# A change to a kernel

A Trainium2 kernel in Tile for eight cores. Each change is traced through the code before it is run; then its result is given, and at the end why.

## The inputs

From the reference program:

~~~python
kernel_name = 'mk_prb_d1_jaxref_r4_c24616'
~~~

The reference program's inputs, by name, type and shape, before any split over the cores:

~~~text
L0_attn_x: bfloat16 [4, 2048, 512]
L0_attn_mu_r: bfloat16 [512]
L0_attn_mu_k: bfloat16 [512]
L0_attn_mu_v: bfloat16 [512]
L0_attn_wkv_w: bfloat16 [512]
L0_attn_wkv_u: bfloat16 [512]
L0_attn_Wr: bfloat16 [512, 512]
L0_attn_Wk: bfloat16 [512, 512]
L0_attn_Wv: bfloat16 [512, 512]
L0_attn_Wo: bfloat16 [512, 512]
L0_ffn_W1: bfloat16 [2048, 512]
L0_ffn_W2: bfloat16 [512, 2048]
L0_ffn_W3: bfloat16 [2048, 512]
~~~

## The kernel

This version passes the check below.

~~~python
import numpy as np
import concourse.bass as bass
from concourse import mybir
from concourse.replica_groups import get_cc_xor_peer_info
F32 = mybir.dt.float32
BF = mybir.dt.bfloat16
AF = mybir.ActivationFunctionType
ALU = mybir.AluOpType
AX = mybir.AxisListType
ET = mybir.EngineType
T = 1024
HT = 512
GROUPS = [list(range(8))]
def input_shard_spec():
    return {
        "L0_attn_x": (("core_a", "core_b"), None, None),
        "L0_ffn_W2": (("core_a", "core_b", "hbm"), None),
    }
def _hadamard(n):
    h = np.array([[1.0]])
    while h.shape[0] < n:
        h = np.block([[h, h], [h, -h]])
    return h
def kernel(tc, ins, outs):
    import ml_dtypes
    nc = tc.nc
    V, S, G, PE = nc.vector, nc.scalar, nc.gpsimd, nc.tensor
    out = outs[0][:, :, :].flatten_outer_dims()
    x = ins["L0_attn_x"][:, :, :].flatten_outer_dims()
    pid = nc.partition_id()
    half = pid % 2
    bf = ml_dtypes.bfloat16
    ident_d = nc.inline_tensor(np.eye(128).astype(bf), name="ident_c")
    had_d = nc.inline_tensor(_hadamard(128).astype(bf), name="had_c")
    mask_d = nc.inline_tensor(np.array([[i % 2] for i in range(8)], np.float32), name="mask_c")
    fix = tc.sbuf_pool(name="fix", bufs=1)
    psum = tc.psum_pool(name="ps", bufs=1)
    with fix as fp, psum as pp, tc.manual_schedule(engines={ET.Activation, ET.DVE, ET.PE, ET.Pool}):
        def bank(name, shape=None, dt=F32):
            return pp.tile(shape or [128, 512], dt, name=name, tag="ps", bufs=6)
        def obank(name):
            return pp.tile([128, 512], F32, name=name, tag="o", bufs=2)
        w1t = fp.tile([128, 4, 2048], BF, name="w1t")
        w3t = fp.tile([128, 4, 2048], BF, name="w3t")
        w2all = fp.tile([128, 8, 1024], BF, name="w2all")
        wot = fp.tile([128, 4, 512], BF, name="wot")
        xa = fp.tile([128, 4, T], BF, name="xa")
        kf = fp.tile([128, 4, T], F32, name="kf")
        vb = fp.tile([128, 4, T], BF, name="vb")
        rs = fp.tile([128, 4, T], BF, name="rs")
        ident = fp.tile([128, 128], BF, name="ident")
        st = fp.tile([128, 12], F32, name="st")
        stall = fp.tile([128, 9, 12], F32, name="stall")
        init = fp.tile([128, 12], F32, name="init")
        wv_ = fp.tile([128, 4], BF, name="wv_")
        uv_ = fp.tile([128, 4], BF, name="uv_")
        weff = fp.tile([128, 4], F32, name="weff")
        uh = fp.tile([128, 4], F32, name="uh")
        nweff = fp.tile([128, 4], F32, name="nweff")
        mixr = [fp.tile([128, 2 * (T + 2)], BF, name=f"mixr{h}") for h in range(2)]
        wrt = fp.tile([128, 4, 512], BF, name="wrt")
        hid = {}
        pend = []
        bg = []
        def flush():
            while pend:
                pend.pop(0)()
        credit = [0.0]
        def fill(budget):
            credit[0] += budget
            while bg and credit[0] >= bg[0][0] / 2:
                c, f = bg.pop(0)
                f()
                credit[0] -= c
            if not bg:
                credit[0] = 0.0
        def mm(b, w, hf, i):
            for c in range(4):
                PE.matmul(b[:], w[:, c, i * 128 : (i + 1) * 128], xa[:, c, hf * HT : (hf + 1) * HT], start=c == 0, stop=c == 3)
        def silu(g):
            sg = fp.tile([128, HT], BF, name="sg", tag="sg", bufs=3)
            S.activation(out=sg[:], in_=g[:], func=AF.Silu)
            return sg
        def mul(hf, i, sg, u, pool):
            h = (pool or fp).tile([128, HT], BF, name="hid", tag=f"hid{hf}", bufs=16)
            V.tensor_tensor(out=h[:], in0=sg[:], in1=u[:], op=ALU.mult)
            hid[hf, i] = h
        def up(hf, i, pool=None, banks=bank):
            g, u = banks("g"), banks("u")
            mm(g, w1t, hf, i)
            mm(u, w3t, hf, i)
            sg = silu(g)
            flush()
            pend.append(lambda: mul(hf, i, sg, u, pool))
        S.preload_act_table_set("natural_log_exp_and_others")
        V.memset(stall[:, 0, 0:4], -1e38)
        V.memset(stall[:, 0, 4:8], 1.0)
        V.memset(stall[:, 0, 8:12], 0.0)
        p1 = tc.sbuf_pool(name="p1", bufs=1)
        with p1 as p:
            xt = p.tile([128, 8, 512], BF, name="xt")
            wtile = p.tile([128, 512], BF, name="wtile")
            G.memset(wtile[:], 1.0)
            xprev = p.tile([1, 512], BF, name="xprev")
            mask = p.tile([1, 1], F32, name="mask")
            had = p.tile([128, 128], BF, name="had")
            iota = p.tile([128, T], F32, name="iota")
            wkt = p.tile([128, 4, 512], BF, name="wkt")
            wvt = p.tile([128, 4, 512], BF, name="wvt")
            w2s = p.tile([128, 16, 64], BF, name="w2s")
            w2raw = p.tile([128, 16, 64], BF, name="w2raw")
            mus = p.tile([128, 3, 4], BF, name="mus")
            muf = p.tile([128, 3, 4], F32, name="muf")
            base = half * T
            def load_x(c, eng):
                eng.dma_start(
                    out=xt[:, 2 * c : 2 * c + 2, :],
                    in_=x[bass.ds(base + c * 256, 256), :].rearrange("(n p) f -> p n f", p=128),
                )
            load_x(0, nc.sync)
            load_x(1, S)
            S.dma_start(out=ident[:], in_=ident_d[:, :])
            S.dma_start(out=wv_[:], in_=ins["L0_attn_wkv_w"][:].rearrange("(k p) -> p k", p=128))
            G.dma_start(out=xprev[:], in_=x[bass.ds(half * (T - 1), 1), :])
            G.dma_start(out=mask[:], in_=mask_d[bass.ds(pid, 1), :])
            load_x(2, S)
            for m, nm in enumerate(("L0_attn_mu_k", "L0_attn_mu_v", "L0_attn_mu_r")):
                G.dma_start(out=mus[:, m, :], in_=ins[nm][:].rearrange("(k p) -> p k", p=128))
            def load_ffn(c, a=0, b=512):
                sl = slice(c * 512 + a, c * 512 + b)
                nc.sync.dma_start_transpose(out=w1t[:, :, sl], in_=ins["L0_ffn_W1"][sl, :])
                nc.sync.dma_start_transpose(out=w3t[:, :, sl], in_=ins["L0_ffn_W3"][sl, :])
            load_ffn(0, 0, 256)
            load_x(3, nc.sync)
            load_ffn(0, 256, 512)
            nc.sync.dma_start_transpose(out=wkt[:], in_=ins["L0_attn_Wk"][:, :])
            nc.sync.dma_start_transpose(out=w2raw[:], in_=ins["L0_ffn_W2"][:, :])
            nc.sync.dma_start_transpose(out=wvt[:], in_=ins["L0_attn_Wv"][:, :])
            G.dma_start(out=had[:], in_=had_d[:, :])
            G.dma_start(out=uv_[:], in_=ins["L0_attn_wkv_u"][:].rearrange("(k p) -> p k", p=128))
            for c in range(1, 4):
                load_ffn(c)
            nc.sync.dma_start_transpose(out=wrt[:], in_=ins["L0_attn_Wr"][:, :])
            nc.sync.dma_start_transpose(out=wot[:], in_=ins["L0_attn_Wo"][:, :])
            stt = p.tile([128, 8, 6], F32, name="stt")
            mv = p.tile([128, 8, 2], F32, name="mv")
            rstd = p.tile([128, 8], F32, name="rstd")
            xb = p.tile([128, 4, T + 2], BF, name="xb")
            mhalf = p.tile([128, 2], F32, name="mhalf")
            G.memset(mhalf[:], -0.5)
            G.iota(iota[:], pattern=[[-1, T]], base=T - 1, channel_multiplier=0, allow_small_or_imprecise_dtypes=True)
            pts = {}
            epst = p.tile([128, 1], F32, name="epst")
            V.memset(epst[:], 1e-5)
            def rsqrt_act(o_, v_, eps):
                S.activation(out=o_, in_=v_, func=AF.Ln, bias=eps)
                S.activation(out=o_, in_=o_, func=AF.Exp, scale=-0.5)
            def ln_stat(g):
                s2 = slice(2 * g, 2 * g + 2)
                for n in range(2 * g, 2 * g + 2):
                    V.bn_stats(out=stt[:, n, :], in_=xt[:, n, :])
                for n in range(2 * g, 2 * g + 2):
                    V.bn_aggr(out=mv[:, n, :], in_=stt[:, n, :])
                if g < 2:
                    rsqrt_act(rstd[:, s2], mv[:, s2, 1], epst[:])
                else:
                    G.tensor_scalar(out=rstd[:, s2], in0=mv[:, s2, 1], scalar1=1e-5, scalar2=None, op0=ALU.add)
                    G.tensor_tensor(out=rstd[:, s2], in0=rstd[:, s2], in1=mhalf[:], op=ALU.pow)
            def ln_norm(g):
                for n in range(2 * g, 2 * g + 2):
                    V.tensor_scalar(out=xt[:, n, :], in0=xt[:, n, :], scalar1=mv[:, n, 0:1], scalar2=rstd[:, n : n + 1], op0=ALU.subtract, op1=ALU.mult)
            def ln_tp(g):
                pt = obank("pt")[:].bitcast(BF).rearrange("p (c t) -> p c t", c=4)
                for m in range(2):
                    for c in range(4):
                        PE.transpose(pt[:, c, m * 128 : (m + 1) * 128], xt[:, 2 * g + m, c * 128 : (c + 1) * 128], ident[:])
                S.copy(out=xa[:, :, g * 256 : (g + 1) * 256], in_=pt[:])
                pts[g] = pt
            def shift(g):
                w_ = 256 if g < 3 else 255
                V.tensor_copy(out=xb[:, :, g * 256 + 1 : g * 256 + 1 + w_], in_=pts[g][:, :, 0:w_])
            sp_ = p.tile([1, 6], F32, name="sp_")
            mp_ = p.tile([1, 2], F32, name="mp_")
            rp_ = p.tile([1, 1], F32, name="rp_")
            xnp = p.tile([1, 512], BF, name="xnp")
            zt = [p.tile([128, T], F32, name=f"z{j}") for j in range(4)]
            wb = obank("warm")
            def warm(k):
                for _ in range(k):
                    PE.matmul(wb[:], wtile[:, 0:128], wtile[:], start=True, stop=True)
            def t_stat(n):
                V.bn_stats(out=stt[:, n, :], in_=xt[:, n, :])
                V.bn_aggr(out=mv[:, n, :], in_=stt[:, n, :])
                rsqrt_act(rstd[:, n : n + 1], mv[:, n, 1:2], epst[:])
            def t_norm(n):
                V.tensor_scalar(out=xt[:, n, :], in0=xt[:, n, :], scalar1=mv[:, n, 0:1], scalar2=rstd[:, n : n + 1], op0=ALU.subtract, op1=ALU.mult)
            def t_tp(n):
                pt = (obank if n < 2 else bank)("pt")[:, 0:256].bitcast(BF).rearrange("p (c t) -> p c t", c=4)
                for c in range(4):
                    PE.transpose(pt[:, c, :], xt[:, n, c * 128 : (c + 1) * 128], ident[:])
                pts[n] = pt
            def t_evac(n):
                S.copy(out=xa[:, :, n * 128 : (n + 1) * 128], in_=pts[n][:])
            def t_shift(n):
                V.tensor_copy(out=xb[:, :, n * 128 + 1 : n * 128 + 129], in_=pts[n][:])
            def mmt(b, w, i, t0, t1):
                for c in range(4):
                    PE.matmul(b[:, t0:t1], w[:, c, i * 128 : (i + 1) * 128], xa[:, c, t0:t1], start=c == 0, stop=c == 3)
            warm(18)
            t_stat(0)
            t_stat(1)
            S.activation(out=weff[:], in_=wv_[:], func=AF.Exp)
            t_norm(0)
            t_tp(0)
            t_stat(2)
            t_evac(0)
            t_norm(1)
            t_tp(1)
            t_stat(3)
            t_evac(1)
            gs = [bank("g") for _ in range(2)]
            us = [bank("u") for _ in range(2)]
            t_norm(2)
            mmt(gs[0], w1t, 0, 0, 128)
            mmt(gs[1], w1t, 1, 0, 128)
            t_tp(2)
            t_evac(2)
            t_norm(3)
            mmt(gs[0], w1t, 0, 128, 256)
            mmt(gs[1], w1t, 1, 128, 256)
            t_tp(3)
            t_evac(3)
            S.preload_act_table_set("silu_and_others")
            V.bn_stats(out=sp_[:], in_=xprev[:])
            V.bn_aggr(out=mp_[:], in_=sp_[:])
            G.tensor_scalar(out=rp_[:], in0=mp_[:, 1:2], scalar1=1e-5, scalar2=None, op0=ALU.add)
            G.tensor_tensor(out=rp_[:], in0=rp_[:], in1=mhalf[0:1, 0:1], op=ALU.pow)
            G.tensor_tensor(out=rp_[:], in0=rp_[:], in1=mask[:], op=ALU.mult)
            for n in range(3):
                t_shift(n)
            V.tensor_copy(out=muf[:], in_=mus[:])
            V.tensor_scalar(out=weff[:], in0=weff[:], scalar1=-1.0, scalar2=None, op0=ALU.mult)
            V.tensor_scalar(out=nweff[:], in0=weff[:], scalar1=-1.0, scalar2=None, op0=ALU.mult)
            V.tensor_scalar(out=xnp[:], in0=xprev[:], scalar1=mp_[:, 0:1], scalar2=rp_[:, 0:1], op0=ALU.subtract, op1=ALU.mult)
            t_shift(3)
            mmt(us[0], w3t, 0, 0, 256)
            mmt(us[1], w3t, 1, 0, 256)
            mmt(gs[0], w1t, 0, 256, 512)
            mmt(gs[1], w1t, 1, 256, 512)
            pv = obank("pv")
            pvb = pv[:, 0:4].bitcast(BF)
            for c in range(4):
                PE.transpose(pvb[:, 2 * c : 2 * c + 1], xnp[0:1, c * 128 : (c + 1) * 128], ident[0:1, 0:1])
            V.tensor_copy(out=xb[:, :, 0:1], in_=pvb.rearrange("p (c t) -> p c t", t=2)[:, :, 0:1])
            G.tensor_scalar(out=zt[2][:], in0=iota[:], scalar1=weff[:, 2:3], scalar2=None, op0=ALU.mult)
            dd = [p.tile([128, 4, HT], BF, name=f"dd{h}") for h in range(2)]
            def diff(hf):
                sl = slice(hf * HT, (hf + 1) * HT)
                V.tensor_tensor(out=dd[hf][:], in0=xa[:, :, sl], in1=xb[:, :, sl], op=ALU.subtract)
            def mix_mul(m, hf, eng, dst=None):
                t = dst if dst is not None else p.tile([128, 4, HT], BF, name="mixt", tag="mixt", bufs=3)
                for c in range(4):
                    if eng is S:
                        S.activation(out=t[:, c, :], in_=dd[hf][:, c, :], func=AF.Copy, scale=muf[:, m, c : c + 1])
                    else:
                        eng.tensor_scalar(out=t[:, c, :], in0=dd[hf][:, c, :], scalar1=muf[:, m, c : c + 1], scalar2=None, op0=ALU.mult)
                return t
            def mix_add(t, hf, eng):
                eng.tensor_tensor(out=t[:], in0=t[:], in1=xb[:, :, hf * HT : (hf + 1) * HT], op=ALU.add)
            def proj(t, w, dst, hf):
                for j in range(4):
                    b = bank("pb")
                    for c in range(4):
                        PE.matmul(b[:], w[:, c, j * 128 : (j + 1) * 128], t[:, c, :], start=c == 0, stop=c == 3)
                    S.copy(out=dst[:, j, hf * HT : (hf + 1) * HT], in_=b[:])
            nmx = p.tile([128, 4], F32, name="nmx")
            nm2 = p.tile([128, 8], F32, name="nm2")
            et = [xt[:, 2 * j : 2 * j + 2, :].rearrange("p n f -> p (n f)") for j in range(4)]
            def zadd(j, hf):
                sl = slice(hf * HT, (hf + 1) * HT)
                if j < 2:
                    V.scalar_tensor_tensor(out=zt[j][:, sl], in0=iota[:, sl], scalar=weff[:, j : j + 1], in1=kf[:, j, sl], op0=ALU.mult, op1=ALU.add)
                else:
                    G.tensor_tensor(out=zt[j][:, sl], in0=zt[j][:, sl], in1=kf[:, j, sl], op=ALU.add)
            def zred(j, hf):
                sl = slice(hf * HT, (hf + 1) * HT)
                V.tensor_reduce(out=nm2[:, 2 * j + hf : 2 * j + hf + 1], in_=zt[j][:, sl], axis=AX.X, op=ALU.max, negate=True)
            mr = [m_[:, 0:2048].rearrange("p (c t) -> p c t", c=4) for m_ in mixr]
            mmt(us[0], w3t, 0, 256, 512)
            mmt(us[1], w3t, 1, 256, 512)
            diff(0)
            mk0 = mix_mul(0, 0, V)
            mix_add(mk0, 0, V)
            for i in range(2):
                sg = silu(gs[i])
                pend.append(lambda i=i, sg=sg: mul(0, i, sg, us[i], None))
            g2, u2 = bank("g"), bank("u")
            mm(g2, w1t, 0, 2)
            mm(u2, w3t, 0, 2)
            mv0 = mix_mul(1, 0, S)
            sg2 = silu(g2)
            flush()
            pend.append(lambda: mul(0, 2, sg2, u2, None))
            ln_stat(2)
            ln_stat(3)
            flush()
            ln_norm(2)
            ln_norm(3)
            G.tensor_scalar(out=zt[3][:], in0=iota[:], scalar1=weff[:, 3:4], scalar2=None, op0=ALU.mult)
            proj(mk0, wkt, kf, 0)
            ln_tp(2)
            ln_tp(3)
            mix_add(mv0, 0, V)
            shift(2)
            shift(3)
            ta = p.tile([128, 16, 64], F32, name="ta")
            tb = p.tile([128, 16, 64], F32, name="tb")
            for q in range(2):
                b = bank("wb")
                PE.matmul(b[:], had[:], w2raw[:, 8 * q : 8 * q + 8, :].rearrange("p a d -> p (a d)"), start=True, stop=True)
                S.activation(out=ta[:, 8 * q : 8 * q + 8, :].rearrange("p a d -> p (a d)"), in_=b[:], func=AF.Copy, scale=float(1.0 / np.sqrt(2048.0)))
            bfly = []
            src, dst = ta, tb
            for lv, h in enumerate((1, 2, 4, 8)):
                d_ = w2s if lv == 3 else dst
                sv = src[:].rearrange("p (g z h) d -> p g z (h d)", z=2, h=h)
                dv = d_[:].rearrange("p (g z h) d -> p g z (h d)", z=2, h=h)
                for o_, op in ((0, ALU.add), (1, ALU.subtract)):
                    bfly.append((dv[:, :, o_, :], sv[:, :, 0, :], sv[:, :, 1, :], op))
                src, dst = d_, src
            def butterfly(k):
                for _ in range(k):
                    o_, a_, b_, op = bfly.pop(0)
                    G.tensor_tensor(out=o_, in0=a_, in1=b_, op=op)
            for j in (2, 3):
                zadd(j, 0)
            butterfly(4)
            diff(1)
            mk1 = mix_mul(0, 1, V)
            mix_add(mk1, 1, V)
            mv1 = mix_mul(1, 1, S)
            proj(mv0, wvt, vb, 0)
            mix_add(mv1, 1, V)
            proj(mk1, wkt, kf, 1)
            for j in (0, 1):
                zadd(j, 0)
                zred(j, 0)
            S.preload_act_table_set("exp_and_others")
            proj(mv1, wvt, vb, 1)
            for j in (2, 3):
                zadd(j, 1)
            butterfly(4)
            for j in range(4):
                if j < 2:
                    zadd(j, 1)
                else:
                    zred(j, 0)
                zred(j, 1)
                V.tensor_tensor(out=nmx[:, j : j + 1], in0=nm2[:, 2 * j : 2 * j + 1], in1=nm2[:, 2 * j + 1 : 2 * j + 2], op=ALU.min)
                S.activation(out=et[j], in_=zt[j][:], func=AF.Exp, bias=nmx[:, j : j + 1], accum_out=st[:, 4 + j : 5 + j])
            mix_mul(2, 0, V, mr[0])
            V.tensor_scalar(out=st[:, 0:4], in0=nmx[:], scalar1=-1.0, scalar2=None, op0=ALU.mult)
            mix_add(mr[0], 0, G)
            for j in range(4):
                V.scalar_tensor_tensor(out=et[j], in0=et[j], scalar=1.0, in1=vb[:, j, :], op0=ALU.mult, op1=ALU.mult, accum_out=st[:, 8 + j : 9 + j])
            S.preload_act_table_set("silu_and_others")
            up(0, 3)
            up(0, 4)
            mix_mul(2, 1, V, mr[1])
            mix_add(mr[1], 1, V)
            flush()
            up(0, 5, banks=obank)
            V.tensor_scalar(out=uh[:], in0=uv_[:], scalar1=0.5, scalar2=None, op0=ALU.mult)
        with tc.collective(replica_groups=GROUPS, shared_outs=[stall[:]], sems=1) as cc:
            inc = cc.remote_dma_broadcast_einops(stall[:, 1:9, :], st[:], remote_sem=cc.sems[0], repeat="R p f -> S p R f")
            cc.wait_inc(cc.sems[0], inc, acquire=[stall[:]])
        with tc.collective(replica_groups=GROUPS, shared_outs=[w2all[:]], sems=1) as cc:
            inc = cc.remote_dma_broadcast_einops(w2all[:], w2s[:].rearrange("p a d -> p (a d)"), remote_sem=cc.sems[0], repeat="R p f -> S p R f")
            cc.wait_inc(cc.sems[0], inc, acquire=[w2all[:]])
        slot = half * pid
        p2 = tc.sbuf_pool(name="p2", bufs=1, reuse_waits="tile")
        with p2 as p:
            w2v = w2all[:].rearrange("p r (a d) -> p r a d", d=64)
            PT = [p.tile([128, T + 1], F32, name=f"P{j}") for j in range(4)]
            AT = [p.tile([128, T], F32, name=f"A{j}") for j in range(4)]
            EB = [p.tile([128, T], BF, name=f"E{j}") for j in range(4)]
            AA = [mixr[j // 2][:, (j % 2) * (T + 2) : (j % 2) * (T + 2) + T + 1] for j in range(4)]
            xr = p.tile([128, 8, 512], BF, name="xr")
            o1 = [p.tile([128, 512], F32, name=f"o1_{n}") for n in range(4)]
            def upq(q, i):
                b = bank("gu")
                t0 = HT + q * 256
                for k, w in enumerate((w1t, w3t)):
                    for c in range(4):
                        PE.matmul(b[:, k * 256 : (k + 1) * 256], w[:, c, i * 128 : (i + 1) * 128], xa[:, c, t0 : t0 + 256], start=c == 0, stop=c == 3)
                sg = fp.tile([128, HT], BF, name="sg", tag="sg", bufs=3)
                S.activation(out=sg[:, 0:256], in_=b[:, 0:256], func=AF.Silu)
                flush()
                def mulq():
                    h = p.tile([128, 256], BF, name="hidq", tag="hidq", bufs=32)
                    V.tensor_tensor(out=h[:], in0=sg[:, 0:256], in1=b[:, 256:512], op=ALU.mult)
                    hid[q + 1, i] = h
                pend.append(mulq)
            def ffn_mm(o, n, stop, c0=0, c1=512):
                hf, q = (0, n) if n < 4 else ((n - 2) // 2, n % 2)
                for i in range(16):
                    PE.matmul(o[:, c0:c1], hid[hf, i][:, q * 128 : (q + 1) * 128], w2v[:, c0 // 64 : c1 // 64, i, :], start=i == 0, stop=stop and i == 15)
            def wo_mm(o, n, start, c0=0, c1=512):
                for j in range(4):
                    PE.matmul(o[:, c0:c1], rs[:, j, n * 128 : (n + 1) * 128], wot[:, j, c0:c1], start=start and j == 0, stop=j == 3)
            gath = [nc.dram_tensor(f"gath{n}", [7, 128, 512 if n < 6 else 256], BF) for n in range(10)]
            def down0(n):
                o = bank("o")
                ffn_mm(o, n, True)
                pend.append(lambda: V.tensor_tensor(out=o1[n][:], in0=o[:], in1=xr[:, n, :], op=ALU.add))
            def finish(n, k=None, c0=0, c1=512):
                k = n if k is None else k
                o = (bank if n < 2 else obank)("o")
                if n < 4:
                    wo_mm(o, n, True)
                    res = o1[n][:]
                else:
                    res = xr[:, n, c0:c1]
                    ffn_mm(o, n, False, c0, c1)
                    wo_mm(o, n, False, c0, c1)
                ob = p.tile([128, 512], BF, name="ob", tag="ob", bufs=4)
                V.tensor_tensor(out=ob[:, c0:c1], in0=o[:, c0:c1], in1=res, op=ALU.add)
                (nc.sync if n < 4 else S).dma_start(out=out[n * 128 : (n + 1) * 128, c0:c1], in_=ob[:, c0:c1])
                for arm in tc.SwitchCoreId([ET.Pool], n=128):
                    rank = arm.logical % 8
                    if rank == 0:
                        if n == 0:
                            cc.wait_entry_barrier(synchronizes=[g_[:, :, :] for g_ in gath])
                        tot = 0
                        for r in range(1, 8):
                            tot += bin(get_cc_xor_peer_info(arm.logical + r, r, node_id_4=arm.node_id_4).peer_dma_mask).count("1")
                        cc.wait_inc(cc.sems[k], tot, acquire=[gath[k][:, :, :]])
                    else:
                        peer = get_cc_xor_peer_info(arm.logical, rank, node_id_4=arm.node_id_4)
                        cc.remote_dma(
                            gath[k][rank - 1, :, :],
                            ob[:, c0:c1],
                            remote_sem=cc.sems[k],
                            pid=peer.peer_pid,
                            routing_id=peer.peer_routing_id,
                            dma_engine_mask=peer.peer_dma_mask,
                        )
            def fetch(n, k=None, c0=0, c1=512):
                k = n if k is None else k
                nc.sync.dma_start(
                    out=out.rearrange("(r n p) f -> n r p f", r=8, p=128)[n, 1:8, :, c0:c1],
                    in_=gath[k][:, :, :],
                    cond=(pid == 0),
                )
            def a_ini():
                V.tensor_copy(out=init[:], in_=stall[:, bass.ds(slot, 1), :].rearrange("p o f -> p (o f)"))
            def a_step(j):
                P = PT[j]
                V.tensor_copy(out=P[:, 0:1], in_=init[:, j : j + 1])
                V.tensor_tensor_scan(out=P[:, 1:], data0=weff[:, j : j + 1].to_broadcast([128, T]), data1=kf[:, j, :], initial=init[:, j : j + 1], op0=ALU.add, op1=ALU.max)
                G.tensor_tensor(out=kf[:, j, :], in0=kf[:, j, :], in1=P[:, 0:T], op=ALU.subtract)
            def a_min(j):
                V.tensor_scalar(out=AT[j][:], in0=kf[:, j, :], scalar1=nweff[:, j : j + 1], scalar2=0.0, op0=ALU.add, op1=ALU.max)
                V.tensor_scalar(out=PT[j][:, 0:T], in0=kf[:, j, :], scalar1=nweff[:, j : j + 1], scalar2=0.0, op0=ALU.add, op1=ALU.min)
            def a_exp(j):
                S.activation(out=AT[j][:], in_=AT[j][:], func=AF.Exp, scale=-1.0)
                S.activation(out=EB[j][:], in_=PT[j][:, 0:T], func=AF.Exp)
            def burst_a(js, hf):
                flush()
                S.preload_act_table_set("exp_and_others")
                bs = []
                for j in range(4):
                    b = obank("pr") if j >= 2 else bank("pr")
                    for c in range(4):
                        PE.matmul(b[:], wrt[:, c, j * 128 : (j + 1) * 128], mr[hf][:, c, :], start=c == 0, stop=c == 3)
                    bs.append(b)
                for n, j in enumerate(js):
                    a_exp(j)
                    for q in (2 * n, 2 * n + 1):
                        S.activation(out=rs[:, q, hf * HT : (hf + 1) * HT], in_=bs[q][:], func=AF.Tanh, scale=0.5)
                S.preload_act_table_set("silu_and_others")
            def b_bb(j):
                G.tensor_tensor(out=AA[j][:, 1:], in0=EB[j][:], in1=vb[:, j, :], op=ALU.mult)
                V.tensor_copy(out=PT[j][:, 0:1], in_=init[:, 4 + j : 5 + j])
                V.tensor_tensor_scan(out=PT[j][:, 1:], data0=AT[j][:], data1=EB[j][:], initial=init[:, 4 + j : 5 + j], op0=ALU.mult, op1=ALU.add)
            def b_aa(j):
                V.tensor_copy(out=AA[j][:, 0:1], in_=init[:, 8 + j : 9 + j])
                V.tensor_tensor_scan(out=AA[j][:, 1:], data0=AT[j][:], data1=AA[j][:, 1:], initial=init[:, 8 + j : 9 + j], op0=ALU.mult, op1=ALU.add)
            def r_aff(j):
                V.tensor_scalar(out=rs[:, j, :], in0=rs[:, j, :], scalar1=0.5, scalar2=0.5, op0=ALU.mult, op1=ALU.add)
            def burst_b():
                S.preload_act_table_set("natural_log_exp_and_others")
                for j in range(4):
                    S.activation(out=PT[j][:, 0:T], in_=PT[j][:, 0:T], func=AF.Ln)
                    S.activation(out=EB[j][:], in_=PT[j][:, 0:T], func=AF.Exp, scale=-1.0)
                    G.tensor_tensor(out=kf[:, j, :], in0=kf[:, j, :], in1=PT[j][:, 0:T], op=ALU.subtract)
                S.preload_act_table_set("silu_and_others")
            al = {}
            def c_act(j, hf):
                sl = slice(hf * HT, (hf + 1) * HT)
                S.activation(out=kf[:, j, sl], in_=kf[:, j, sl], func=AF.Tanh, bias=uh[:, j : j + 1], scale=0.5)
                al[j, hf] = p.tile([128, HT], BF, name="al", tag="al", bufs=3)
                S.activation(out=al[j, hf][:], in_=kf[:, j, sl], func=AF.Copy, scale=0.5, bias=0.5)
            def c_step(j, hf):
                sl = slice(hf * HT, (hf + 1) * HT)
                R = p.tile([128, HT], BF, name="R", tag="R", bufs=2)
                V.tensor_tensor(out=R[:], in0=AA[j][:, sl], in1=EB[j][:, sl], op=ALU.mult)
                q = p.tile([128, HT], BF, name="q", tag="q", bufs=2)
                V.tensor_tensor(out=q[:], in0=vb[:, j, sl], in1=R[:], op=ALU.subtract)
                V.tensor_tensor(out=q[:], in0=q[:], in1=al[j, hf][:], op=ALU.mult)
                V.tensor_tensor(out=q[:], in0=q[:], in1=R[:], op=ALU.add)
                V.tensor_tensor(out=rs[:, j, sl], in0=rs[:, j, sl], in1=q[:], op=ALU.mult)
            def ups(hf, i0, i1, budget=1.3):
                for i in range(i0, i1):
                    up(hf, i, p if hf else None)
                    fill(budget)
            a_ini()
            a_step(0)
            ups(0, 6, 7)
            a_step(1)
            flush()
            a_min(0)
            ups(0, 7, 8)
            a_step(2)
            flush()
            a_min(1)
            ups(0, 8, 10)
            burst_a((0, 1), 0)
            S.dma_start(out=xr[:], in_=x[bass.ds(half * T, T), :].rearrange("(n p) f -> p n f", p=128))
            a_step(3)
            a_min(2)
            for j in range(2):
                bg.append((2.3, lambda j=j: b_bb(j)))
                if j == 0:
                    bg.append((1.3, lambda: a_min(3)))
                bg.append((2.3, lambda j=j: b_aa(j)))
            ups(0, 10, 13)
            burst_a((2, 3), 1)
            for j in range(2, 4):
                bg.append((2.3, lambda j=j: b_bb(j)))
                bg.append((2.3, lambda j=j: b_aa(j)))
            ups(0, 13, 16, 1.4)
            flush()
            for n in range(4):
                down0(n)
            fill(99)
            burst_b()
            flush()
            for n in range(4):
                r_aff(n)
            todo = [(q, i) for q in range(2) for i in range(16)]
            def upqs(k, budget):
                for _ in range(k):
                    upq(*todo.pop(0))
                    fill(budget)
            for j in range(4):
                c_act(j, 0)
                bg.append((1.9, lambda j=j: c_step(j, 0)))
                upqs(2, 0.8)
            fill(99)
            upqs(4, 0)
            flush()
            with tc.collective(replica_groups=GROUPS, shared_outs=[g_[:, :, :] for g_ in gath], sems=10) as cc:
                for n in range(4):
                    finish(n)
                for n in range(4):
                    fetch(n)
                for j in range(4):
                    c_act(j, 1)
                    bg.append((1.9, lambda j=j: c_step(j, 1)))
                    upqs(3, 0.7)
                upqs(2, 0.7)
                fill(99)
                flush()
                for n in (4, 5):
                    finish(n)
                    fetch(n)
                upqs(6, 0)
                flush()
                for n, k, c0, c1 in ((6, 6, 0, 256), (6, 7, 256, 512), (7, 8, 0, 256), (7, 9, 256, 512)):
                    finish(n, k, c0, c1)
                    fetch(n, k, c0, c1)
~~~

## The check

Each version is built for the chip and then run in the instruction-level simulator with its race detector on. The run must end, and the outputs must be finite and agree with the reference within bounds. A version can fail by a data race, a semaphore race, a deadlock, NaN or inf, wrong values, a read of memory that it has not written, or a refusal by the build. The simulator fills memory that was never written with NaN and refuses most reads of bytes that still belong to an earlier tile. Tile gives a tile its slot at its first write; tiles of one tag take their slots in the order in which the code first writes them, while other ready work may be reordered; a deadlock over slots is found when the kernel is built. The race detector takes semaphore waits and drains, with what follows from them, as order. Queue order serves between TensorE's matmuls and transposes, except in the row-tile case below; on another engine it does not order a compute instruction's write after an earlier compute instruction's read, whatever the distance. It also counts as data races, when nothing orders them, two engines on one PSUM bank and 32-partition quadrant, reads included; two matmuls from different row tiles of one tiling mode into one bank and quadrant; and two Pool instructions in which different Q7 cores both read or both write the same 16 partitions, the cores being counted from each operand's start partition. A wait on an engine's compute instruction covers its earlier compute instructions. Most reads of SBUF or PSUM bytes last written under another tensor's name are refused, padding included.

## Change 1, to the kernel above

~~~diff
--- before.py
+++ after.py
@@ -27,8 +27,6 @@
     V, S, G, PE = nc.vector, nc.scalar, nc.gpsimd, nc.tensor
     out = outs[0][:, :, :].flatten_outer_dims()
     x = ins["L0_attn_x"][:, :, :].flatten_outer_dims()
-    pid = nc.partition_id()
-    half = pid % 2
     bf = ml_dtypes.bfloat16
     ident_d = nc.inline_tensor(np.eye(128).astype(bf), name="ident_c")
     had_d = nc.inline_tensor(_hadamard(128).astype(bf), name="had_c")
@@ -92,13 +90,15 @@
             sg = silu(g)
             flush()
             pend.append(lambda: mul(hf, i, sg, u, pool))
-        S.preload_act_table_set("natural_log_exp_and_others")
         V.memset(stall[:, 0, 0:4], -1e38)
         V.memset(stall[:, 0, 4:8], 1.0)
         V.memset(stall[:, 0, 8:12], 0.0)
         p1 = tc.sbuf_pool(name="p1", bufs=1)
         with p1 as p:
             xt = p.tile([128, 8, 512], BF, name="xt")
+            xt0 = p.tile([128, 2, 512], BF, name="xt0")
+            nc.sync.dma_start(out=xt0[:], in_=x.rearrange("(h n p) f -> n p h f", p=128, h=2)[0])
+            nc.sync.dma_start(out=ident[:], in_=ident_d[:, :])
             wtile = p.tile([128, 512], BF, name="wtile")
             G.memset(wtile[:], 1.0)
             xprev = p.tile([1, 512], BF, name="xprev")
@@ -111,15 +111,17 @@
             w2raw = p.tile([128, 16, 64], BF, name="w2raw")
             mus = p.tile([128, 3, 4], BF, name="mus")
             muf = p.tile([128, 3, 4], F32, name="muf")
+            pid = nc.partition_id()
+            half = pid % 2
+            S.preload_act_table_set("natural_log_exp_and_others")
             base = half * T
             def load_x(c, eng):
                 eng.dma_start(
                     out=xt[:, 2 * c : 2 * c + 2, :],
                     in_=x[bass.ds(base + c * 256, 256), :].rearrange("(n p) f -> p n f", p=128),
                 )
-            load_x(0, nc.sync)
+            S.dma_start(out=xt[:, 1, :], in_=x[bass.ds(base + 128, 128), :])
             load_x(1, S)
-            S.dma_start(out=ident[:], in_=ident_d[:, :])
             S.dma_start(out=wv_[:], in_=ins["L0_attn_wkv_w"][:].rearrange("(k p) -> p k", p=128))
             G.dma_start(out=xprev[:], in_=x[bass.ds(half * (T - 1), 1), :])
             G.dma_start(out=mask[:], in_=mask_d[bass.ds(pid, 1), :])
@@ -188,12 +190,14 @@
             def warm(k):
                 for _ in range(k):
                     PE.matmul(wb[:], wtile[:, 0:128], wtile[:], start=True, stop=True)
+            def xin(n):
+                return xt0[:, bass.ds(half, 1), :].rearrange("p o f -> p (o f)") if n == 0 else xt[:, n, :]
             def t_stat(n):
-                V.bn_stats(out=stt[:, n, :], in_=xt[:, n, :])
+                V.bn_stats(out=stt[:, n, :], in_=xin(n))
                 V.bn_aggr(out=mv[:, n, :], in_=stt[:, n, :])
                 rsqrt_act(rstd[:, n : n + 1], mv[:, n, 1:2], epst[:])
             def t_norm(n):
-                V.tensor_scalar(out=xt[:, n, :], in0=xt[:, n, :], scalar1=mv[:, n, 0:1], scalar2=rstd[:, n : n + 1], op0=ALU.subtract, op1=ALU.mult)
+                V.tensor_scalar(out=xt[:, n, :], in0=xin(n), scalar1=mv[:, n, 0:1], scalar2=rstd[:, n : n + 1], op0=ALU.subtract, op1=ALU.mult)
             def t_tp(n):
                 pt = (obank if n < 2 else bank)("pt")[:, 0:256].bitcast(BF).rearrange("p (c t) -> p c t", c=4)
                 for c in range(4):
@@ -206,7 +210,7 @@
             def mmt(b, w, i, t0, t1):
                 for c in range(4):
                     PE.matmul(b[:, t0:t1], w[:, c, i * 128 : (i + 1) * 128], xa[:, c, t0:t1], start=c == 0, stop=c == 3)
-            warm(18)
+            warm(15)
             t_stat(0)
             t_stat(1)
             S.activation(out=weff[:], in_=wv_[:], func=AF.Exp)
@@ -267,6 +271,9 @@
                 return t
             def mix_add(t, hf, eng):
                 eng.tensor_tensor(out=t[:], in0=t[:], in1=xb[:, :, hf * HT : (hf + 1) * HT], op=ALU.add)
+            def add_c(t, hf, cs):
+                for c in cs:
+                    G.tensor_tensor(out=t[:, c, :], in0=t[:, c, :], in1=xb[:, c, hf * HT : (hf + 1) * HT], op=ALU.add)
             def proj(t, w, dst, hf):
                 for j in range(4):
                     b = bank("pb")
@@ -297,20 +304,26 @@
             g2, u2 = bank("g"), bank("u")
             mm(g2, w1t, 0, 2)
             mm(u2, w3t, 0, 2)
+            sg2 = silu(g2)
+            g3, u3 = obank("g"), obank("u")
+            mm(g3, w1t, 0, 3)
+            mm(u3, w3t, 0, 3)
             mv0 = mix_mul(1, 0, S)
-            sg2 = silu(g2)
-            flush()
-            pend.append(lambda: mul(0, 2, sg2, u2, None))
+            sg3 = silu(g3)
+            flush()
+            mul(0, 2, sg2, u2, None)
+            add_c(mv0, 0, (0, 1))
             ln_stat(2)
+            add_c(mv0, 0, (2,))
             ln_stat(3)
-            flush()
+            add_c(mv0, 0, (3,))
+            mul(0, 3, sg3, u3, None)
             ln_norm(2)
             ln_norm(3)
             G.tensor_scalar(out=zt[3][:], in0=iota[:], scalar1=weff[:, 3:4], scalar2=None, op0=ALU.mult)
             proj(mk0, wkt, kf, 0)
             ln_tp(2)
             ln_tp(3)
-            mix_add(mv0, 0, V)
             shift(2)
             shift(3)
             ta = p.tile([128, 16, 64], F32, name="ta")
@@ -338,8 +351,8 @@
             diff(1)
             mk1 = mix_mul(0, 1, V)
             mix_add(mk1, 1, V)
+            proj(mv0, wvt, vb, 0)
             mv1 = mix_mul(1, 1, S)
-            proj(mv0, wvt, vb, 0)
             mix_add(mv1, 1, V)
             proj(mk1, wkt, kf, 1)
             for j in (0, 1):
@@ -364,12 +377,12 @@
             for j in range(4):
                 V.scalar_tensor_tensor(out=et[j], in0=et[j], scalar=1.0, in1=vb[:, j, :], op0=ALU.mult, op1=ALU.mult, accum_out=st[:, 8 + j : 9 + j])
             S.preload_act_table_set("silu_and_others")
-            up(0, 3)
             up(0, 4)
+            up(0, 5)
             mix_mul(2, 1, V, mr[1])
             mix_add(mr[1], 1, V)
             flush()
-            up(0, 5, banks=obank)
+            up(0, 6, banks=obank)
             V.tensor_scalar(out=uh[:], in0=uv_[:], scalar1=0.5, scalar2=None, op0=ALU.mult)
         with tc.collective(replica_groups=GROUPS, shared_outs=[stall[:]], sems=1) as cc:
             inc = cc.remote_dma_broadcast_einops(stall[:, 1:9, :], st[:], remote_sem=cc.sems[0], repeat="R p f -> S p R f")
@@ -516,15 +529,15 @@
                     fill(budget)
             a_ini()
             a_step(0)
-            ups(0, 6, 7)
+            ups(0, 7, 8)
             a_step(1)
             flush()
             a_min(0)
-            ups(0, 7, 8)
+            ups(0, 8, 9)
             a_step(2)
             flush()
             a_min(1)
-            ups(0, 8, 10)
+            ups(0, 9, 12)
             burst_a((0, 1), 0)
             S.dma_start(out=xr[:], in_=x[bass.ds(half * T, T), :].rearrange("(n p) f -> p n f", p=128))
             a_step(3)
@@ -534,12 +547,12 @@
                 if j == 0:
                     bg.append((1.3, lambda: a_min(3)))
                 bg.append((2.3, lambda j=j: b_aa(j)))
-            ups(0, 10, 13)
+            ups(0, 12, 14)
             burst_a((2, 3), 1)
             for j in range(2, 4):
                 bg.append((2.3, lambda j=j: b_bb(j)))
                 bg.append((2.3, lambda j=j: b_aa(j)))
-            ups(0, 13, 16, 1.4)
+            ups(0, 14, 16, 1.4)
             flush()
             for n in range(4):
                 down0(n)
~~~

### Trace

1. Hunks in order.
 - `pid`/`half` move from the top of `kernel` to after the p1 tiles, and the first activation-table preload moves with them.
 - New p1 tile `xt0` [128, 2, 512] BF, loaded on sync for both halves. `ident` loads on sync.
 - `load_x(0, nc.sync)` is replaced by an S load of `xt[:, 1, :]`.
 - `xin(n)` feeds `t_stat` and `t_norm`. The warm count goes from 18 to 15.
 - `add_c` on G replaces the V `mix_add(mv0, 0, V)`.
 - Up block 3 moves early: `g3`, `u3` on tag "o", a fourth `sg`, and `mul(0, 2)`, `mul(0, 3)` issued directly.
 - `proj(mv0, …)` moves ahead of `mv1`.
 - The later up blocks are renumbered 4, 5, 6, and the `ups` ranges become 7-8, 8-9, 9-12, 12-14, 14-16.

2. Loading of `xt0`: x holds 2048 rows, since `base = half * T` reaches 1024 and 1024 more follow. `"(h n p) f -> n p h f"` with h=2, p=128 gives n=8, and index 0 gives rows h*1024 + p. Thus `xt0[:, half, :]` equals the rows that `load_x(0)` put in `xt[:, 0, :]`. Tile 1 is rows base+128 to base+255, as before.
 Does anything read `xt[:, 0, :]` before a write? `t_stat(0)` reads `xin(0)`, and `t_norm(0)` writes `xt[:, 0, :]` before `t_tp(0)` reads it. Closed by `out=xt[:, n, :], in0=xin(n)`.
 The register-offset read on V has the same form as `stall[:, bass.ds(slot, 1), :]` in `a_ini`, and half is 0 or 1 against a dimension of 2. The moved `pid` precedes every printed use, the first being `base = half * T`.

3. SBUF space, bytes per partition padded to 32.
 - fix: w1t, w3t, w2all 49152; wot 4096; xa 8192; kf 16384; vb 8192; rs 8192; ident 256; small tiles 736; mixr 8256; wrt 4096; sg 3072; hid0 16384. Sum 127008.
 - p1 before: xt 8192; wtile, xprev, xnp 3072; iota, wkt, wvt 12288; w2s, w2raw 4096; xb 8224; zt 16384; dd 8192; mixt 12288; ta, tb 8192; had 256; small tiles 640. Sum 81824.
 - With `xt0` at 2048 the total is 210880, against about 208 KiB. It fits by about 2,000.

4. Tag "o", two slots. Order of first writes: `wb`, pt0, pt1, pv, g3, u3, pt(2), pt(3). g3 takes pt1's slot, free after `t_evac(1)` and `t_shift(1)`. u3 takes pv's, free after the V copy into `xb[:, :, 0:1]`. The `ln_tp` tiles need `silu(g3)` and `mul(0, 3)`, both issued ahead of `ln_tp(2)` and neither waiting on it. No cycle.
 Tag "ps" has six: gs0, gs1, pt2, pt3, us0, us1, then g2, u2 reuse pt2 and pt3 after `t_shift(3)`. The `proj(mk0)` banks wait on silus and muls that need no later PE work. Closed.

5. Tag "sg", three slots. At `sg3 = silu(g3)` sg0, sg1 and sg2 are live, and `flush()` with `mul(0, 0)` is written afterwards. Does this deadlock? `silu(g3)` on S waits for `mul(0, 0)` on V. That V instruction needs sg0 and us0, both earlier on S and PE, and the V work ahead of it (`diff(0)`, `mk0`) does not wait on `silu(g3)`. Different engines and no cycle, so it closes.

6. `add_c` on G: `mv0` comes from S chunk by chunk. `xb` columns 0-511 come from the pvb copy and `t_shift(0..3)`, all issued earlier. The operands are BF in SBUF from partition 0, legal for GpSimd: the Trainium skill's PSUM page bars it from PSUM only, and none is used here. The in-place add keeps each Q7 core on its own partitions.
 G then runs the rstd operations of `ln_stat`, which need only V's `bn_aggr`. V first waits for `add_c` through `ln_norm`, and `add_c` waits on S `mv0`, which needs only `dd[0]`. No cycle.
 `proj(mv0)` ahead of `mv1` makes S copy banks first. `mv1` takes mk0's mixt slot, whose reader `proj(mk0)` is earlier. Fine.

7. Up coverage for half 0: 0, 1, 2, 3, then 4, 5, 6, then 7, 8, 9-11, 12-13, 14-15. Sixteen hid tiles for 16 slots, all written before `down0`. `w1t` columns 384-511 for i=3 come from `load_ffn(0, 256, 512)`. Closed.

8. The `ups` ranges also drive `fill`, so do the background entries still come out before their consumers? After `burst_a((0, 1), 0)` the queue is, by `bg.append`: b_bb(0) 2.3, a_min(3) 1.3, b_aa(0) 2.3, b_bb(1) 2.3, b_aa(1) 2.3.
 The earlier `ups(0, 9, 12)` ran with `bg` empty, and `if not bg: credit[0] = 0.0` leaves credit 0. The rule is `while bg and credit[0] >= bg[0][0] / 2`.

9. Passing code, `ups(0, 10, 13)`, three fills of 1.3.
 - Fill 1: 1.3 ≥ 1.15, b_bb(0) issued, credit -1.0.
 - Fill 2: 0.3 against 0.65, nothing.
 - Fill 3: 1.6 ≥ 0.65, a_min(3) issued, credit 0.3, and b_aa(0) needs 1.15, so it stops.
 a_min(3) was thus issued on the last trip before `burst_a((2, 3), 1)`.

10. Changed code, `ups(0, 12, 14)`, two fills.
 - i=12: b_bb(0) issued, credit -1.0.
 - i=13: credit 0.3 < 0.65, nothing.
 Then `burst_a((2, 3), 1)` runs with a_min(3) still at the head of `bg`. Could its `flush()` issue it? No: `flush` empties `pend`, not `bg`. Is a_min(3) called elsewhere? Only `bg.append((1.3, lambda: a_min(3)))`; the direct calls cover j = 0, 1, 2.

11. In that burst the second trip is j=3: `a_exp(3)` issues `S.activation(out=AT[j][:], in_=AT[j][:], func=AF.Exp, scale=-1.0)`. The only writer of `AT[3]` before it would be a_min's `V.tensor_scalar(out=AT[j][:], …)`, now issued later. `a_step(3)` writes `PT[3]` and `kf`, not `AT[3]`. So the activation reads `AT[3]` before any write under that name. `AT[3]` lies in p2, laid over the closed p1, so its bytes are fresh or belong to an earlier tile. `EB[3]` would also come from `PT[3]` still holding the scan result, because a_min's `min` has not run.

12. This is fixed by the Python issue order and met on every schedule: dependencies are recorded from that order, so no wait can restore a_min(3) ahead of the read. Wrong decay values would follow, but the read of unwritten `AT[3]` comes first. The early hunks (`xt0`, `sg3`, `g3`/`u3`, `add_c`) close. The remaining doubt is whether the build refuses the unwritten tile before the simulator does. Forecast: a read of memory never written or still belonging to another tile.

Verdict before the run: it reads memory that it has not written, or goes out of bounds (chance of passing: 3 in 100).

### Result

The version read memory that it had not written, or went out of bounds.

~~~text
concourse.bass_interp.WorkerFailure: Worker process crashed during simulation: 1 (exit code 1), 2 (exit code 1), 3 (exit code 1), 4 (exit code 1), 5 (exit code 1), 6 (exit code 1), 7 (exit code 1), 8 (exit code 1)
Worker 1 raised RuntimeError: Attempt to read data for sbuf tensor A3_644 (id: 83) accessed memory that's potentially conflicting with
- w2raw_141 (line 111, id: 36)
- mus_142 (line 112, id: 37)
- muf_143 (line 113, id: 38)
- stt_179 (line 147, 
~~~

## Trying a fix

Steps 10 and 11 found it: worker 1's A3_644 is `AT[3]`, read unwritten by `a_exp(3)`; w2raw_141, mus_142, muf_143 and stt_179 are p1 tiles beneath. `ups(0, 12, 14)` must issue `a_min(3)` within two fills; a budget of 1.6 does, keeping the new ranges.

~~~diff
--- before.py
+++ after.py
@@ -548,5 +548,5 @@
                     bg.append((1.3, lambda: a_min(3)))
                 bg.append((2.3, lambda j=j: b_aa(j)))
-            ups(0, 12, 14)
+            ups(0, 12, 14, 1.6)
             burst_a((2, 3), 1)
             for j in range(2, 4):
~~~

Fill 1 has 1.6 against 1.15, issues b_bb(0) and leaves -0.7. Fill 2 has 0.9 against 0.65 and issues `a_min(3)`, before `burst_a((2, 3), 1)`. Space and slots stay as they are. The later two fills issue only b_aa(0); `fill(99)` drains the rest before `burst_b()`. The main risk is a fault in the early hunks, such as the register-offset read of `xt0`, that the crash hid. Chance of passing: 88 in 100.

The patched version passed the check.

The run confirms that a budget of 1.6 puts `a_min(3)` ahead of `burst_a((2, 3), 1)` and the check reported no second fault behind the crash; the patched version was not run on a chip. The patch cures the fault and keeps the new ranges. "`ups(0, 12, 14)` must issue `a_min(3)`" is too strong: a direct `a_min(3)` before the burst, with its `bg` entry removed, would also supply the write. The early hunks were run only together, not one by one.

## Why change 1 failed

The check refuses most reads of bytes last written under another tensor's name, this one included, and dependencies follow the issue order. Before the change, the third trip of `ups(0, 10, 13)` issued `a_min(3)` ahead of the burst.

A chip would be harmed too (not run): the exponential would take stale bytes, `EB[3]` would come from the unclamped scan result, and a late `a_min(3)` would overwrite `AT[3]` after its exponential.

The trace in hindsight. The forecast was right and by the true cause. Steps 8 to 10 decided it, counting credit in `fill`, and step 11 carried it to the read. Step 6 says that the S writes of `mv0` need only `dd[0]`; they also read `muf` and stand behind `silu(g2)` on S, but neither waits on `add_c`, so its finding of no cycle stands. The numbers recount: credits -1.0, 0.3 and 1.6, thresholds 1.15 and 0.65.

Step 3's sums recount: its listed items add to 127008 and 81824, and with `xt0` at 2048 the total is 210880, which fits in about 208 KiB with about 2,000 to spare.

The result settles the doubt in step 12: the build accepted the kernel and the simulator refused the read. The patched version passed, which agrees with the trace's finding that the early hunks close.

To carry over. When a change alters the number of trips or the budget of a loop that also drains a credit-based work queue, recount whether each queued entry is still issued before the code that consumes its result, here `a_min(3)` before `a_exp(3)`.
